# A change to a kernel

A Trainium2 kernel in raw Bass. Each change is traced through the code before it is run; then its result is given, and at the end why.

## The inputs

The reference program's inputs, by name, type and shape:

~~~text
x: float32 [4, 256, 128]
ctx_1024: float32 [4, 512, 128]
L0_attn_W_dq: float32 [64, 128]
L0_attn_W_uq: float32 [128, 64]
L0_attn_W_dkv: float32 [64, 128]
L0_attn_W_uk: float32 [128, 64]
L0_attn_W_uv: float32 [128, 64]
L0_attn_W_o: float32 [128, 128]
L0_xattn_Wq: float32 [128, 128]
L0_xattn_Wkv: float32 [128, 256]
L0_xattn_Wout: float32 [128, 128]
L0_xattn_bout: float32 [128]
L0_ffn_Win: float32 [128, 64]
L0_ffn_bin_: float32 [64]
L0_ffn_W1: float32 [64, 16]
L0_ffn_b1: float32 [64, 16]
L0_ffn_W2: float32 [64, 16]
L0_ffn_b2: float32 [64]
L0_ffn_Wout: float32 [64, 128]
L0_ffn_bout: float32 [128]
~~~

## The kernel

This version passes the check below. Parts that the changes do not touch are left out, as marked.

~~~python
import concourse.bass as bass
from concourse import mybir
from contextlib import ExitStack
F32 = mybir.dt.float32
F32R = mybir.dt.float32r
BF16 = mybir.dt.bfloat16
ALU = mybir.AluOpType
ACT = mybir.ActivationFunctionType
AX = mybir.AxisListType
B, T, C = 4, 256, 128
MEM = 512
NH, HS = 16, 8
KVL = QL = 64
NG, HG = 4, 4
P = 128
QT = T // P
KT2 = (MEM + T) // P
PARTS = 3
SLOTS = 6
STRIP = 32
PAIRS = NH // 2
HALF = P // 2
DATA = SLOTS * HS
ROWS = DATA + PARTS
# ... lines 25 to 28 left out
BANK = 512
FM, FH = 64, 16
FG = FM * FH // P
FS = FM // HG
UNITS = 2 * B
UNIT_ORDER = (0, 1, 2, 3, 4, 5, 6, 7)
ORDER = [(u, g) for u in UNIT_ORDER for g in range(NG)]
STEPS = len(ORDER)
# ... lines 37 to 51 stand in the diff
MLP = ("x2T", "s", "hid", "g", "mo")
LATE = [(("qk", 0), 0), (("qk", 1), 0), (("v1", 0), 1), (("qk", 2), 2), (("v1", 1), 4), (("m", 0), 4), (("vm", 0), 5),
        (("qk", 3), 9), (("m", 1), 9), (("vm", 1), 10), (("m", 2), 17), (("vm", 2), 20), (("m", 3), 26),
        (("vm", 3), 23)]
LATE_STEP = dict(LATE)
COST = {"start": 7500, "s_ahead": 2200, "t_ahead": 1700, "slack": 60, "lat": 200, "switch": 110, "load": 90,
# ... lines 58 to 72 stand in the diff
def group(t):
    return ORDER[t][1]
def kind(t):
    return 1 if unit(t) < B else 2
def s_units(t):
    own = [("own", j, 0) for j in range(HG)]
    return own if kind(t) == 1 else [("mem", 2 * a + r, qt) for a in range(2) for qt in range(QT) for r in range(2)] + own
def key_tiles(t):
    return (0, 1) if kind(t) == 1 else (0, 1, 4, 5, 2, 3)
# ... lines 82 to 87 stand in the diff
    return kind(t) == 2 and own_tile(t, k) is not None
# ... lines 89 to 95 stand in the diff
    return s_units(s[1])[s[2]][1] % 2 if s[0] == "S" else s[3]
def score_cols(s):
    if s[0] == "S":
        return (P + T + T, 3) if masked_before(s) else (MEM, 1)
    cols = 2 * (T if own_tile(s[1], s[2]) != 1 else P)
    return (cols + T, 3) if masked_before(s) else (cols, 2)
def schedule():
    plan, done, on_act = [], {}, set()
# ... lines 104 to 107 left out
    slot_of, before = {}, {}
    NEVER = float("inf")
    chain = []
    pv_order, t_order, spl_order = [], [], []
    mode = ["whole"]
# ... lines 113 to 118 stand in the diff
        if mode_of(s) != mode[0]:
            return max(max(half_free) + COST["switch"], free["pe"] + COST["switch"], r)
        return max(half_free[half_of(s)] if s[0] in ("S", "T") else max(half_free), free["pe"], r)
    def run_pe(s, r, cost):
# ... lines 123 to 135 left out
        cols, matmuls = score_cols(s)
# ... lines 137 to 139 left out
    def ready(s):
        what, n = s[0], s[1]
# ... lines 142 to 145 left out
        if what == "T":
            r = when(("rows", n))
            place = len(t_order)
            if place >= PRING:
                r = max(r, when(("pv",) + t_order[place - PRING][1:3]))
            return r
        if what == "pv":
            r = when(("probs",) + s[1:])
# ... lines 154 to 160 stand in the diff
            return NEVER
        return when(*follows[what](*s[1:]))
    def slot_for(s, start):
# ... lines 164 to 194 left out
    def emit(s):
        plan.append(s)
        what, n = s[0], s[1]
# ... lines 198 to 200 left out
        if what in ("S", "T") or what in MISC:
            r = max(r, take_slot(s, pe_start(s, r)))
        if what in ("S", "T"):
            if what == "T" and s[3]:
                t_order.append(s)
            after_scores(s, run_half(s, r))
        elif what == "pv":
# ... lines 208 to 214 stand in the diff
                end = run("act", end, ACT_COST[what])
                chain.append(("rows", n))
            elif what in SPLIT:
                end = run("dve", run("act", end, ACT_COST[what]) + 60, DVE_COST[what])
                done[("low",) + s] = run(*(("dve", end, DVE_COST["low"]) if low_on_dve(s) else ("pool", end + 60, POOL_COST["low"])))
            elif what in EITHER:
                if max(free["act"], end) + ACT_COST[what] <= max(free["dve"], end) + DVE_COST[what]:
                    on_act.add(s)
                    end = run("act", end, ACT_COST[what])
                else:
                    end = run("dve", end, DVE_COST[what])
            else:
                end = run("dve", end, DVE_COST[what])
# ... lines 228 to 238 left out
            elif what == "hid":
                if s[2] == HG - 1:
                    chain.append(("g", n))
            elif what in ("yT", "x2T", "s", "g"):
# ... lines 243 to 258 stand in the diff
            done[s] = run("pool", end + 60, POOL_COST["rstd"]) + 60
            chain.append(("apply", "ln1", n))
        elif what == "apply":
            done[s] = run("act", r + 60, ACT_COST["apply"]) + 60
# ... lines 263 to 265 left out
    def fill(gap):
        k = min(range(FREE_BANKS), key=lambda k: (free_at[k], -k))
        n = int(min(gap, 4000) * COST["filled"] // COST["fill"])
        if free_at[k] <= free["pe"] and n:
            plan.append(("warm", n, k, holder[k]))
            mode[0] = "whole"
            free["pe"] += n * COST["fill"] + COST["switch"]
# ... lines 273 to 278 stand in the diff
    follows = {"shift": lambda t: [("nmax", t)], "rows": lambda t: [("shift", t)],
# ... lines 280 to 287 stand in the diff
               "x2T": lambda b: [("apply", "wo", b)] + ([("g", b - 1)] if b else []),
               "s": lambda b: [("x2T", b)],
               "hid": lambda b, i: [("s", b)] + ([("mo", b - 1)] if b else []),
               "g": lambda b: [("hid", b, j) for j in range(HG)], "mo": lambda b: [("g", b)]}
    chain += [s for s, _ in LATE]
    maxima = [("S", t, i) for t in range(STEPS) for i in range(len(s_units(t)))]
    exps = [("T", t, k, r) for t in range(STEPS) for k in range(len(key_tiles(t))) for r in range(2)]
    pvs = [("pv", t, k) for t in range(STEPS) for k in range(len(key_tiles(t)))]
# ... lines 296 to 342 left out
def decoder_layer(nc, x_rows, xT, ctxT, w64, wa, wb, biases, out):
    ctx = ExitStack()
    with ctx:
        def sb(name, shape, dt=F32):
            return ctx.enter_context(nc.sbuf_tensor(name, shape, dt))
# ... lines 348 to 352 left out
        wb_sb = sb("wb_sb", [P, WB_COLS])
        fold = sb("fold", [P, 3, P])
        w1 = sb("w1", [P, 3, P])
# ... lines 356 to 360 left out
        minus_half = sb("minus_half", [P, QT])
        bias_sb = sb("bias_sb", [P, 2 * C])
        x_sb = sb("x_sb", [P, B * QT, C])
        xT_sb = sb("xT_sb", [P, B * T])
# ... lines 365 to 372 stand in the diff
        pm1 = sb("pm1", [P, 2, HG, 6])
        pm2 = sb("pm2", [P, 2, HG, 6])
        maxima = sb("maxima", [P, ROWBUFS, QT, HG])
# ... lines 376 to 382 stand in the diff
        stats = sb("stats", [P, QT, 6])
        moments = sb("moments", [P, QT, 2])
        vpe = sb("vpe", [P, QT])
        rstd = sb("rstd", [P, QT])
        minus_mean = sb("minus_mean", [P, QT])
        offset = sb("offset", [P, QT])
        x1b = sb("x1b", [P, B, QT, C])
        x1T = sb("x1T", [P, 2, T])
# ... lines 391 to 398 stand in the diff
        heads = bank(HEADS_BANK)
        w64_in, wa_in, wb_in, bias_in = (sem(n) for n in ("w64_in", "wa_in", "wb_in", "bias_in"))
        x_in, xT_in, xT_rest_in, ctxT_in = sem("x_in"), sem("xT_in"), sem("xT_rest_in"), sem("ctxT_in")
        warm_ready, const_v, neg_zero, neg_ready, ident_ready, unit_ready, pm_ready, heads_zero = (
            sem(n) for n in ("warm_ready", "const_v", "neg_zero", "neg_ready", "ident_ready", "unit_ready", "pm_ready", "heads_zero"))
        qk_ones, km_ones = [sem(f"qk_ones{u}") for u in range(B)], sem("km_ones")
        fold_ready, fold_act, fold_dve = sem("fold_ready"), sem("fold_act"), sem("fold_dve")
# ... lines 406 to 410 left out
        rows_in = [sem(f"rows_in{g}") for g in range(NG)]
        causal_done, pv_done, drained = sem("causal_done"), sem("pv_done"), sem("drained")
        split_ready, split_high, split_left = sem("split_ready"), sem("split_high"), sem("split_left")
        split_mid = [sem(f"split_mid{n}") for n in range(UNITS + B)]
        split_done = [sem(f"split_done{n}") for n in range(UNITS + B)]
        put_done = [sem(f"put_done{n}") for n in range(UNITS + B)]
        qk_in = [sem(f"qk_in{u}") for u in range(UNITS)]
        m_in = [sem(f"m_in{b}") for b in range(B)]
# ... lines 419 to 427 left out
        pv_no = numbered(s for s in plan if s[0] == "pv")
        tile_no = numbered(s[1:3] for s in plan if s[0] == "T" and s[3] == 0)
# ... lines 430 to 437 left out
        split_no = numbered(s for s in plan if s[0] in SPLIT)
        splits = list(split_no)
# ... lines 440 to 447 left out
        def emptied(s):
# ... lines 449 to 452 left out
            if s in split_no:
                return split_left, split_no[s] + 1
            return (act_misc_done, act_no[s] + 1) if s in act_no else (dve_misc_done, dve_no[s] + 1)
# ... lines 456 to 462 stand in the diff
            tile = spl[:, split_no[s] % SPL, :, :]
            if s[0] == "m":
# ... lines 465 to 470 stand in the diff
            what, n = s[0], s[1]
            if what == "x1T":
# ... lines 473 to 481 stand in the diff
            return tile[HALF * r:HALF * r + rows]
        def wb1(name):
            return wb_sb[:, WB[name]:WB[name] + 1]
# ... lines 485 to 487 left out
        def send_rows(engine, t):
            g = group(t)
            for r in range(2):
# ... lines 491 to 496 stand in the diff
            _, mid, low = parts_of(s)
            if s[0] == "m":
                engine.tensor_copy(mid, rest).then_inc(split_mid[i], 1)
            else:
                engine.tensor_copy(mid, rest.rearrange("p (n t) -> p n t", n=2)).then_inc(split_mid[i], 1)
            return rest, mid, low
        @block.sync
        def _(sp):
            sp.dma_start(w64_sb[:, :], w64).then_inc(w64_in, 16)
# ... lines 506 to 553 stand in the diff
                    sp.dma_start(out[b].rearrange("(n p) c -> p n c", p=P), x1[:, b, :, :]).then_inc(stored[b], 16)
            for b in range(B):
                sp.wait_ge(stored[b], 16)
        @block.gpsimd
        def _(pool):
            def ones_under_memory(b):
                ones_under(nc.gpsimd, km[:, b]).then_inc(km_ones, 1)
# ... lines 561 to 563 left out
            for r in range(2):
                rows = half(neg, r, STRIP)
                nc.gpsimd.affine_select(out=rows, in_=rows, compare_op=ALU.is_ge, fill=NEG, base=0,
                                        pattern=[[STRIP, HG], [-1, P]], channel_multiplier=1).then_inc(neg_ready, 1)
                pool.wait_ge(neg_ready, r + 1)
            for r in range(2):
                rows = half(negT, r, STRIP)
                nc.gpsimd.affine_select(out=rows, in_=rows, compare_op=ALU.is_ge, fill=NEG, base=0,
                                        pattern=[[-STRIP, HG], [1, P]], channel_multiplier=-1).then_inc(neg_ready, 1)
                pool.wait_ge(neg_ready, r + 3)
# ... lines 574 to 583 stand in the diff
                    t = s[1]
                    n = step_no[t]
                    pool.wait_ge(combined, n + 1)
                    if n >= ROWBUFS:
                        x = [x for x in step_no if step_no[x] == n - ROWBUFS][0]
                        sem_, value = misc_ready(("shift", x))
# ... lines 590 to 592 left out
                    high, mid, low = (max_s[:, t % ROWBUFS, :, :, k, :] for k in range(PARTS))
# ... lines 594 to 599 left out
                    nc.gpsimd.tensor_sub(low, rest, mid).then_inc(max_split, 1)
# ... lines 601 to 610 left out
                elif s in split_no and not low_on_dve(s):
# ... lines 612 to 615 left out
                    if s[0] == "m":
                        nc.gpsimd.tensor_sub(low, rest, mid).then_inc(split_done[i], 1)
                    else:
                        nc.gpsimd.tensor_sub(low[0], rest[:, 0:T], mid[:, 0, :])
                        nc.gpsimd.tensor_sub(low[1], rest[:, T:], mid[:, 1, :]).then_inc(split_done[i], 1)
                elif s in ln_no:
# ... lines 622 to 627 left out
                    nc.gpsimd.tensor_tensor(rstd[:, :], vpe[:, :], minus_half[:, :], ALU.pow).then_inc(pool_step, 1)
# ... lines 629 to 631 left out
                elif s[0] == "apply" and s[1] != "mo":
                    kind_, b = s[1], s[2]
                    pool.wait_ge(bias_in, 16)
                    pool.wait_ge(x1_ready if kind_ == "ln1" else x2_ready, order_of[kind_][(kind_, b)] + 1)
                    bias = bias_sb[:, 0:C] if kind_ == "ln1" else bias_sb[:, C:2 * C]
                    for i in range(QT):
                        last = nc.gpsimd.tensor_add(x1b[:, b, i, :], x1[:, b, i, :], bias)
                    last.then_inc(x1b_ready if kind_ == "ln1" else x2b_ready, 1)
# ... lines 640 to 649 stand in the diff
            nc.scalar.activation(ident_b[:, :], ident, ACT.Copy).then_inc(ident_ready, 1)
# ... lines 651 to 658 stand in the diff
                    t, k, r = s[1:]
                    ring = tile_no[(t, k)]
                    act.wait_ge(t_ready, t_no[s] + 1)
                    if ring >= PRING:
                        act.wait_ge(pv_done, ring - PRING + 1)
                    cols = T if own_tile(t, k) == 1 else BANK
                    nc.scalar.activation(probs[:, ring % PRING, r, 0:cols], bank_of(s)[:, 0:cols], ACT.Exp,
# ... lines 666 to 676 stand in the diff
                    if i >= SPL:
                        act.wait_ge(put_done[i - SPL], put_size(i - SPL))
                    m = bank_of(s) if what == "m" else bank_of(s).rearrange("p (n t) -> p n t", n=2)
                    nc.scalar.activation(parts_of(s)[0], m, ACT.Copy).then_inc(split_high, 1)
                elif what == "apply":
                    kind_, b = s[1], s[2]
                    act.wait_ge(rstd_ready, ln_no[s[1:]] + 1)
                    for i in range(QT):
# ... lines 685 to 690 stand in the diff
                    send_rows(act, s[1])
                elif s in act_no:
                    act.wait_ge(act_misc_ready, act_no[s] + 1)
                    m = bank_of(s)
                    if what == "shift":
                        t = s[1]
                        if t >= ROWBUFS:
                            act.wait_ge(rows_in[group(t - ROWBUFS)], rows_landed(t - ROWBUFS))
                        last = nc.scalar.activation(shift_rows[:, t % ROWBUFS, :], m[0:PARTS * HG, 0:T], ACT.Copy, scale=-1.0)
                    elif what == "hid":
                        last = nc.scalar.activation(hid[:, 2 * s[2]:2 * s[2] + 2, :].rearrange("p f t -> p (f t)"), m, ACT.Relu)
                    elif what in ("s", "g"):
# ... lines 703 to 708 stand in the diff
        @block.vector
        def _(dve):
# ... lines 711 to 714 left out
                dve.wait_ge(vec_step, steps[0])
            def fold_out(n, dst):
# ... lines 717 to 723 stand in the diff
            fold_out(3, fold[0:KVL, 2, :])
            ones_under(nc.vector, qk[:, 0, :, 1, :]).then_inc(qk_ones[0], 1)
            ones_under(nc.vector, qk[:, 1, :, 1, :]).then_inc(qk_ones[1], 1)
            def res_free(s):
                if ln_no[s]:
                    last = norms[ln_no[s] - 1]
                    dve.wait_ge({"ln1": x1_ready, "wo": x2_ready, "mo": x3_ready}[last[0]], order_of[last[0]][last] + 1)
            def row_moments():
                for i in range(QT):
                    last = nc.vector.bn_stats(stats[:, i, :], res[:, i, :])
# ... lines 734 to 736 left out
                last.then_inc(var_ready, 1)
            for s in plan:
                what = s[0]
                if what == "S":
# ... lines 741 to 749 left out
                    if src == "mem":
                        nc.vector.tensor_reduce(pm[:, place, 1 + 4 * qt:2 + 4 * qt], m, axis=AX.X, op=ALU.max).then_inc(reduced, 1)
# ... lines 752 to 774 left out
                elif what == "ln1":
                    b = s[1]
                    sem_, value = emptied(("norm", b))
                    dve.wait_ge(sem_, value)
                    dve.wait_ge(x_in, 16)
# ... lines 780 to 782 left out
                elif s in dve_no:
                    dve.wait_ge(dve_misc_ready, dve_no[s] + 1)
                    m = bank_of(s)
                    if what == "norm":
# ... lines 787 to 791 left out
                        nc.vector.tensor_tensor(dst, o[:, :, :, 0:HS], sums, ALU.mult).then_inc(dve_misc_done, 1)
                    elif what in ("wo", "mo"):
                        b, n = s[1], ln_no[s]
                        res_free(s)
                        if what == "wo":
                            dve.wait_ge(x1b_ready, order_of["ln1"][("ln1", b)] + 1)
# ... lines 798 to 805 left out
                                                    0.0).then_inc(dve_misc_done, 1)
                    elif what in ("s", "g"):
# ... lines 808 to 813 stand in the diff
        def _(pe):
            ident = wa_sb[:, WA["ident"]:WA["ident"] + P]
            def w64c(name, cols=P):
# ... lines 817 to 823 stand in the diff
                for _ in range(n):
                    nc.tensor.matmul(m[:, 0:T], warm[:, 0:P], warm[:, 0:T], start=True, stop=True)
# ... lines 826 to 843 left out
            pe.wait_ge(fold_act, 3)
            pe.wait_ge(heads_zero, 1)
# ... lines 846 to 907 left out
            for s in plan:
# ... lines 909 to 918 left out
                elif what == "pv":
                    t, k = s[1], s[2]
                    g, u = group(t), unit(t)
                    b, kt = u % B, key_tiles(t)[k]
                    last_stage = ("T", t, k, 1)
# ... lines 924 to 942 stand in the diff
                    m = bank_of(s)
                    if what == "shift":
                        t = s[1]
                        pe.wait_ge(max_split, step_no[t] + 1)
                        for qt in range(QT):
                            parts = max_s[:, t % ROWBUFS, qt].rearrange("p r k a -> p (r k a)")
                            last = nc.tensor.matmul(m[0:PARTS * HG, qt * P:(qt + 1) * P], parts, ident_b[:, :], start=True,
# ... lines 950 to 962 stand in the diff
                            pe.wait_ge(x1_ready, order_of["ln1"][("ln1", b)] + 1)
                            src = x1[:, b]
                        elif what == "yT":
                            wait_misc(("norm", B + b))
                            src = y[:, b % 2]
                        else:
                            pe.wait_ge(x2_ready, order_of["wo"][("wo", b)] + 1)
                            src = x1[:, b]
                        for i in range(QT):
                            last = nc.tensor.transpose(m[:, i * P:(i + 1) * P], src[:, i, :], ident)
                    elif what == "qk":
# ... lines 974 to 977 left out
                        else:
                            wait_misc(("x1T", u - B))
# ... lines 980 to 982 left out
                    elif what == "m":
                        if s[1] == 0:
                            pe.wait_ge(wb_in, 16)
                            pe.wait_ge(ctxT_in, 16)
# ... lines 987 to 1032 left out
                    last.then_inc(sem_, 1)
def kernel(**inputs):
# ... lines 1035 to 1039 left out
    def in_strips(w):
        o = np.zeros((HG, STRIP) + w.shape[1:], f32)
        o[:, 0:FS] = w.reshape((HG, FS) + w.shape[1:])
        return o.reshape((P,) + w.shape[1:])
    x, c = a["x"], a["ctx_1024"]
    dq, uqT = a["attn_W_dq"], a["attn_W_uq"].T
    w1 = np.zeros((HG, STRIP, 2, FS // 2, FH), f32)
    w2 = np.zeros((FS // 2, FH, FG, STRIP), f32)
    for m in range(FM):
        j, i = m // FS, m % FS
        k, n = i // (FS // 2), i % (FS // 2)
# ... lines 1051 to 1056 stand in the diff
        "x_rows": x.reshape(B * T, C),
        "xT": x.reshape(B * T, C).T,
# ... lines 1059 to 1065 stand in the diff
    }
    arrays = {k: np.ascontiguousarray(v) for k, v in arrays.items()}
# ... lines 1068 to 1073 left out
~~~

## The check

Each version is built for the chip and then run in the instruction-level simulator with its race detector on. The run must end, and the outputs must be finite and agree with the reference within bounds. A version can fail by a data race, a semaphore race, a deadlock, NaN or inf, wrong values, a read of memory that it has not written, or a refusal by the build. The simulator fills memory that was never written with NaN and refuses most reads of bytes that still belong to an earlier tile.

## Change 1, to the kernel above

~~~diff
--- before.py
+++ after.py
@@ -37,15 +37,18 @@
 FREE_BANKS = 7
 HEADS_BANK = 7
 PRING = 8
-SPL = 6
+SPL = 5
+V2BUFS = 3
 ROWBUFS = 4
-BLANK_AFTER = (0, 2, 4, 6)
+BLANK_AFTER = (2, 4, 6, 8)
 W64 = {"dq": 0, "uqT": 128, "dkv": 256}
 W64_COLS = 384
 WA = {"uk": 0, "uv": 64, "oT": 128, "ident": 256}
 WA_COLS = 384
 WB = {"q": 0, "k": 128, "v": 256, "out": 384, "win": 512, "fout": 640, "w1": 768, "w2": 1024, "bin": 1280, "b2": 1281}
 WB_COLS = 1284
+VG, VJ = 3 * (HS + 1), 10 * (HS + 1)
+VCOLS = HG * VJ
 EITHER = ("v1", "vm", "v2", "x1T", "yT", "x2T", "s", "hid", "g")
 SPLIT = ("qk", "m")
 MISC = ("shift", "norm", "wo", "mo") + EITHER + SPLIT
@@ -58,15 +61,15 @@
         "window": 0, "borrow": 400, "gap": 500, "fill": 115, "filled": 0.6, "pv_soon": 300, "pv_few": 1,
         "pv_left": 3, "pv_hold": 200, "p_misc": 0.0, "p_late": 1.0, "p_mlp": 0.5, "p_behind": 2.0, "p_pv": 2.2,
         "p_pv_on": 2.5, "p_row": 0.0, "p_switch": 2}
-PE_COST = {"pv": 430, "pv_half": 225, "shift": 120, "norm": 1050, "x1T": 220, "yT": 220, "x2T": 220, "qk": 880,
+PE_COST = {"pv": 430, "pv_half": 225, "shift": 120, "norm": 1000, "x1T": 220, "yT": 220, "x2T": 220, "qk": 880,
            "m": 880, "v1": 900, "vm": 900, "v2": 450, "wo": 450, "s": 430, "hid": 440, "g": 900, "mo": 450}
-ACT_COST = {"T512": 477, "T256": 265, "shift": 264, "drain": 264, "x1T": 264, "yT": 264, "x2T": 264, "qk": 480, "m": 480,
+ACT_COST = {"T512": 477, "T256": 265, "shift": 264, "drain": 480, "x1T": 264, "yT": 264, "x2T": 264, "qk": 480, "m": 480,
             "v1": 480, "vm": 480, "v2": 264, "s": 430, "g": 430, "hid": 480, "rows": 900, "apply": 530}
 DVE_COST = {"S512": 598, "S384": 465, "comb": 95, "norm": 850, "x1T": 340, "yT": 340, "x2T": 340, "qk": 600, "m": 600,
             "v1": 600, "vm": 600, "v2": 340, "s": 400, "g": 400, "hid": 600, "ln1": 1450, "wo": 1450, "mo": 1450,
             "low": 900}
 POOL_COST = {"hilo": 1100, "causal": 600, "rstd": 1320, "after": 870, "low": 1950}
-SP_COST = {"put_qk": 1800, "put_m": 1300, "take_qk": 900, "take_m": 900, "put_lands": 3000, "take_lands": 3500, "rows": 900,
+SP_COST = {"put": 450, "take": 450, "put_lands": 2800, "take_lands": 3000, "rows": 900,
            "rows_land": 2200}
 def unit(t):
     return ORDER[t][0]
@@ -82,6 +85,9 @@
 def own_tile(t, k):
     kt = key_tiles(t)[k] - (0 if kind(t) == 1 else MEM // P)
     return kt if kt >= 0 else None
+def last_pv(u):
+    t = ORDER.index((u, NG - 1))
+    return "pv", t, len(key_tiles(t)) - 1
 def masked_before(s):
     return s_units(s[1])[s[2]][0] == "own" if s[0] == "S" else kind(s[1]) == 1
 def masked_after(t, k):
@@ -89,7 +95,11 @@
 def rows_on_act(t):
     return kind(t) == 1
 def low_on_dve(s):
-    return s == ("qk", 0)
+    return s[0] == "qk" and s[1] < B
+def on_both_queues(s):
+    return s[0] == "qk" and s[1] < 3
+def puts(s):
+    return 4 if s[0] == "qk" else 3
 def mode_of(s):
     return {"S": "tiles", "T": "tiles", "pv": "columns", "shift": "columns", "hid": "strips", "g": "columns"}.get(s[0], "whole")
 def half_of(s):
@@ -113,6 +123,8 @@
     def run(engine, ready, cost):
         free[engine] = max(free[engine], ready) + cost
         return free[engine]
+    def issue(s, r, cost):
+        return max(run("sp", r, cost), run("act", r, cost)) if on_both_queues(s) else run("sp", r, 2 * cost)
     def when(*stages):
         return max((done.get(s, NEVER) for s in stages), default=0)
     def pe_start(s, r):
@@ -154,7 +166,7 @@
             u = unit(n)
             if s[2] == 0:
                 r = max(r, when(*([("v1", u // 2)] if u < B else [("vm", u - B), ("v2", u - B)])))
-            return max(r, when(("drain", n - 1))) if s[2] == 0 and n else r
+            return max(r, when(("drain", n - 1))) if s[2] == 0 and group(n) == 0 and n else r
         if what in ("ln1", "wo", "mo") and any(x[0] == "apply" for x in chain):
             return NEVER
         if what == "mo" and n < B - 1 and ("wo", B - 1) in chain:
@@ -208,7 +220,8 @@
             done[s] = run_pe(s, r, PE_COST["pv_half" if own_tile(n, s[2]) == 1 else "pv"]) + COST["lat"]
             pv_order.append(s)
             if s[2] == len(key_tiles(n)) - 1:
-                chain.append(("drain", n))
+                if group(n) == NG - 1:
+                    chain.append(("drain", n))
         elif what in MISC:
             end = run_pe(s, r, PE_COST[what]) + COST["lat"]
             if what == "shift":
@@ -243,16 +256,15 @@
                 chain.extend({"yT": [("wo", n)], "x2T": [("s", n)], "s": [("hid", n, j) for j in range(HG)], "g": [("mo", n)]}[what])
         elif what == "drain":
             done[s] = run("act", r + 60, ACT_COST["drain"]) + 60
-            if group(n) == NG - 1:
-                chain.append(("norm", unit(n)))
+            chain.append(("norm", unit(n)))
         elif what == "rows":
             done[s] = (run("act", r + 100, ACT_COST["rows"]) if rows_on_act(n) else run("sp", r, SP_COST["rows"])) \
                 + SP_COST["rows_land"]
         elif what == "put":
-            done[s] = run("sp", r, SP_COST["put_" + s[1]]) + SP_COST["put_lands"]
+            done[s] = issue(s[1:], r, SP_COST["put"] * puts(s[1:])) + SP_COST["put_lands"]
             chain.append(("take",) + s[1:])
         elif what == "take":
-            done[s] = done[("q_in" if s[1] == "qk" else "m_in", s[2])] = run("sp", r, SP_COST["take_" + s[1]]) \
+            done[s] = done[("q_in" if s[1] == "qk" else "m_in", s[2])] = issue(s[1:], r, SP_COST["take"]) \
                 + SP_COST["take_lands"]
         elif what == "ln1":
             end = run("dve", r + 60, DVE_COST["ln1"])
@@ -273,6 +285,8 @@
     def spl_free():
         n = len(spl_order) - SPL
         return [("put",) + spl_order[n]] if n >= 0 else []
+    def v2_free(b):
+        return [last_pv(B + b - V2BUFS)] if b >= V2BUFS else []
     def y_free(u):
         at = UNIT_ORDER.index(u) - 2
         return [("yT", UNIT_ORDER[at] - B)] if at >= 0 and UNIT_ORDER[at] >= B else []
@@ -280,8 +294,8 @@
                "drain": lambda t: [("pv", t, len(key_tiles(t)) - 1)] + ([("norm", unit(t - 2 * NG))] if t >= 2 * NG else []),
                "norm": lambda u: [("drain", ORDER.index((u, NG - 1)))] + y_free(u),
                "ln1": lambda b: [("norm", b)], "apply": lambda what, b: [(what, b)],
-               "x1T": lambda b: [("apply", "ln1", b)], "v2": lambda b: [("x1T", b)],
-               "v1": lambda c: [], "vm": lambda b: [],
+               "x1T": lambda b: [("apply", "ln1", b)], "v2": lambda b: [("x1T", b)] + v2_free(b),
+               "v1": lambda c: [], "vm": v2_free,
                "qk": lambda u: ([("x1T", u - B)] if u >= B else []) + spl_free(),
                "m": lambda b: spl_free(), "put": lambda what, n: [("low", what, n)], "take": lambda what, n: [("put", what, n)],
                "yT": lambda b: [("norm", B + b)], "wo": lambda b: [("yT", b)],
@@ -365,8 +379,8 @@
         ctxT_sb = sb("ctxT_sb", [P, B * MEM])
         qk = sb("qk", [P, B, PAIRS, 2, T], BF16)
         km = sb("km", [P, B, PAIRS, MEM], BF16)
-        v1 = sb("v1", [P, B * QT, NH, HS + 1])
-        v2 = sb("v2", [P, B, KT2, NH, HS + 1])
+        v1 = sb("v1", [P, B * QT, VCOLS])
+        v2 = sb("v2", [P, V2BUFS, KT2, VCOLS])
         spl = sb("spl", [P, SPL, 2 * PARTS, T], BF16)
         left = sb("left", [P, SPL, BANK])
         probs = sb("probs", [P, PRING, 2, BANK])
@@ -376,7 +390,7 @@
         max_left = sb("max_left", [P, ROWBUFS, QT, HG])
         max_s = sb("max_s", [P, ROWBUFS, QT, 2, PARTS, 2], BF16)
         shift_rows = sb("shift_rows", [PARTS * HG, ROWBUFS, T], BF16)
-        headsT = sb("headsT", [P, 2 * NG, T])
+        headsT = sb("headsT", [P, 2, 2, T])
         rsum = sb("rsum", [P, 2, QT, NH])
         y = sb("y", [P, 2, QT, C])
         res = sb("res", [P, QT, C])
@@ -391,8 +405,8 @@
         x1 = x_sb.rearrange("p (b q) c -> p b q c", b=B)
         yT, x2T, s_sb, g_sb = (xT_sb[:, n * T:(n + 1) * T] for n in range(4))
         hid = ctxT_sb.rearrange("p (f t) -> p f t", f=FG)
-        scr_qk = nc.dram_tensor("scr_qk", [UNITS, P, SLOTS, 2, T], BF16, kind="Internal").ap()
-        scr_m = nc.dram_tensor("scr_m", [B, P, SLOTS, MEM], BF16, kind="Internal").ap()
+        scr_qk = nc.dram_tensor("scr_qk", [UNITS, 2, SLOTS, HALF, 2, T], BF16, kind="Internal").ap()
+        scr_m = nc.dram_tensor("scr_m", [B, 2, SLOTS, HALF, MEM], BF16, kind="Internal").ap()
         psum = ctx.enter_context(nc.psum_tensor("psum", [P, 8 * BANK], F32))
         def bank(n, banks=1):
             return psum[:, n * BANK:(n + banks) * BANK]
@@ -456,7 +470,7 @@
         def rows_landed(t):
             return 32 * sum(1 for x in range(t + 1) if group(x) == group(t))
         def put_size(i):
-            return 16 * (4 if splits[i][0] == "qk" else 3)
+            return 16 * 2 * puts(splits[i])
         def bank_of(s):
             return bank(bank_of_stage[s])
         def parts_of(s):
@@ -465,6 +479,9 @@
                 third = tile.rearrange("p (n k) t -> p n (k t)", n=PARTS)
                 return third[:, 2, :], third[:, 1, :], third[:, 0, :]
             return tile[:, 0::5, :], tile[:, 2:4, :], (tile[:, 4, :], tile[:, 1, :])
+        def values_of(tiles):
+            heads_ = tiles.rearrange("p n (j c) -> p (n j) c", j=HG)
+            return heads_.rearrange("p n (g c) -> p n g c", c=HS + 1)[:, :, 0::3, :]
         def own_blocks(m):
             return m[:, 0:3 * P].rearrange("p (n c) -> p n c", n=3)
         def copy_out(s, m):
@@ -473,9 +490,15 @@
                 return x1T[:, n % 2, :], m[:, 0:T]
             if what in ("yT", "x2T"):
                 return {"yT": yT, "x2T": x2T}[what], m[:, 0:T]
-            dst = {"v1": v1[:, 4 * n:4 * n + 4] if n < 2 else None, "vm": v2[:, n, 0:4], "v2": v2[:, n, 4:6]}[what]
+            dst = {"v1": v1[:, 4 * n:4 * n + 4] if n < 2 else None, "vm": v2[:, n % V2BUFS, 0:4],
+                   "v2": v2[:, n % V2BUFS, 4:6]}[what]
             cols = dst.shape[1] * P
-            return dst.rearrange("p n h d -> p (n h) d")[:, :, 0:HS], m[:, 0:cols].rearrange("p (n d) -> p n d", d=HS)
+            return values_of(dst)[:, :, :, 0:HS], m[:, 0:cols].rearrange("p (n g d) -> p n g d", g=NG, d=HS)
+        def values_free(engine, s):
+            if s[0] in ("v1", "vm", "v2"):
+                engine.wait_ge(const_v, 1 if s[0] == "v1" else 3)
+                if s[0] != "v1" and s[1] >= V2BUFS:
+                    engine.wait_ge(pv_done, pv_no[last_pv(B + s[1] - V2BUFS)] + 1)
         def strip(tile, j, rows):
             return tile[STRIP * j:STRIP * j + rows]
         def half(tile, r, rows):
@@ -491,6 +514,34 @@
                 rows = PARTS * 2
                 dst = qk[HALF * r + DATA:HALF * r + ROWS, unit(t) % B, 2 * g:2 * g + 2, 0, :]
                 engine.dma_start(dst, shift_rows[rows * r:rows * (r + 1), t % ROWBUFS, :]).then_inc(rows_in[g], 16)
+        def put_half(engine, s, r):
+            what, n = s
+            i = split_no[s]
+            engine.wait_ge(split_done[i], 1)
+            parts = half(spl[:, i % SPL, :, :], r, HALF)
+            if what == "qk":
+                scr = scr_qk[n, r].rearrange("s f a t -> f s a t")
+                engine.dma_start(scr[:, 0:3, :, :], parts).then_inc(put_done[i], 16)
+                engine.dma_start(scr[:, 3:5, 0, :], parts[:, 0:4:2, :]).then_inc(put_done[i], 16)
+                engine.dma_start(scr[:, 3:5, 1, :], parts[:, 3:6:2, :]).then_inc(put_done[i], 16)
+                engine.dma_start(scr[:, 5, :, :], parts[:, 0::5, :]).then_inc(put_done[i], 16)
+            else:
+                scr, third = scr_m[n, r].rearrange("s f t -> f s t"), parts.rearrange("p (n k) t -> p n (k t)", n=PARTS)
+                engine.dma_start(scr[:, 0:3, :], third).then_inc(put_done[i], 16)
+                engine.dma_start(scr[:, 3:5, :], third[:, 1:3, :]).then_inc(put_done[i], 16)
+                engine.dma_start(scr[:, 5, :], third[:, 2, :]).then_inc(put_done[i], 16)
+        def take_half(engine, s, r):
+            what, n = s
+            i = split_no[s]
+            engine.wait_ge(put_done[i], put_size(i))
+            if what == "qk":
+                engine.wait_ge(qk_ones[n % B], 1)
+                src = scr_qk[n, r].rearrange("s (d p) a t -> (s d) (p a t)", p=PAIRS)
+                engine.dma_start(half(qk[:, n % B], r, DATA).rearrange("k p a t -> k (p a t)"), src).then_inc(qk_in[n], 16)
+            else:
+                engine.wait_ge(km_ones, n + 1)
+                src = scr_m[n, r].rearrange("s (d p) t -> (s d) (p t)", p=PAIRS)
+                engine.dma_start(half(km[:, n], r, DATA).rearrange("k p t -> k (p t)"), src).then_inc(m_in[n], 16)
         def low_parts(engine, s):
             i = split_no[s]
             rest = left[:, i % SPL, :]
@@ -506,48 +557,24 @@
             sp.dma_start(wa_sb[:, :], wa).then_inc(wa_in, 16)
             sp.wait_ge(wa_in, 16)
             sp.dma_start(xT_sb[:, T:], xT[:, T:]).then_inc(xT_rest_in, 16)
-            sp.dma_start(wb_sb[:, :], wb).then_inc(wb_in, 16)
             for s in plan:
                 if s[0] == "rows" and not rows_on_act(s[1]):
                     sem_, value = emptied(("shift", s[1]))
                     sp.wait_ge(sem_, value)
                     send_rows(sp, s[1])
                 elif s[0] == "put":
-                    what, n = s[1], s[2]
-                    i = split_no[(what, n)]
-                    sp.wait_ge(split_done[i], 1)
-                    parts = spl[:, i % SPL, :, :]
-                    if what == "qk":
-                        scr = scr_qk[n]
-                        sp.dma_start(scr[:, 0:3, :, :], parts).then_inc(put_done[i], 16)
-                        sp.dma_start(scr[:, 3:5, 0, :], parts[:, 0:4:2, :]).then_inc(put_done[i], 16)
-                        sp.dma_start(scr[:, 3:5, 1, :], parts[:, 3:6:2, :]).then_inc(put_done[i], 16)
-                        sp.dma_start(scr[:, 5, :, :], parts[:, 0::5, :]).then_inc(put_done[i], 16)
-                    else:
-                        scr, third = scr_m[n], parts.rearrange("p (n k) t -> p n (k t)", n=PARTS)
-                        sp.dma_start(scr[:, 0:3, :], third).then_inc(put_done[i], 16)
-                        sp.dma_start(scr[:, 3:5, :], third[:, 1:3, :]).then_inc(put_done[i], 16)
-                        sp.dma_start(scr[:, 5, :], third[:, 2, :]).then_inc(put_done[i], 16)
+                    for r in range(1 if on_both_queues(s[1:]) else 2):
+                        put_half(sp, s[1:], r)
                 elif s[0] == "take":
-                    what, n = s[1], s[2]
-                    i = split_no[(what, n)]
-                    sp.wait_ge(put_done[i], put_size(i))
-                    if what == "qk":
-                        sp.wait_ge(qk_ones[n % B], 1)
-                        src = scr_qk[n].rearrange("(p r d) s a t -> r (d s) p (a t)", p=PAIRS, r=2)
-                        for r in range(2):
-                            dst = half(qk[:, n % B], r, DATA).rearrange("k p a t -> k p (a t)")
-                            sp.dma_start(dst, src[r]).then_inc(qk_in[n], 16)
-                        if i == 1:
-                            sp.dma_start(ctxT_sb[:, :], ctxT).then_inc(ctxT_in, 16)
-                        elif i == 2:
-                            sp.dma_start(x_sb[:, :, :], x_rows.rearrange("(n p) c -> p n c", p=P)).then_inc(x_in, 16)
-                            sp.dma_start(bias_sb[:, :], biases.to_broadcast([P, 2 * C])).then_inc(bias_in, 16)
-                    else:
-                        sp.wait_ge(km_ones, n + 1)
-                        src = scr_m[n].rearrange("(p r d) s t -> r (d s) p t", p=PAIRS, r=2)
-                        for r in range(2):
-                            sp.dma_start(half(km[:, n], r, DATA), src[r]).then_inc(m_in[n], 16)
+                    for r in range(1 if on_both_queues(s[1:]) else 2):
+                        take_half(sp, s[1:], r)
+                    if s[1:] == ("qk", 1):
+                        sp.dma_start(wb_sb[:, :], wb).then_inc(wb_in, 16)
+                    elif s[1:] == ("qk", 2):
+                        sp.dma_start(x_sb[:, :, :], x_rows.rearrange("(n p) c -> p n c", p=P)).then_inc(x_in, 16)
+                        sp.dma_start(bias_sb[:, :], biases.to_broadcast([P, 2 * C])).then_inc(bias_in, 16)
+                    elif s[1:] == ("qk", 3):
+                        sp.dma_start(ctxT_sb[:, :], ctxT).then_inc(ctxT_in, 16)
                 elif s[0] == "apply" and s[1] == "mo":
                     b = s[2]
                     sp.wait_ge(x3_ready, order_of["mo"][("mo", b)] + 1)
@@ -574,10 +601,14 @@
             nc.gpsimd.memset(pm1[:, :, :, :], NEG).then_inc(pm_ready, 1)
             nc.gpsimd.memset(pm2[:, :, :, :], NEG).then_inc(pm_ready, 1)
             ones_under(nc.gpsimd, qk[:, 2, :, 1, :]).then_inc(qk_ones[2], 1)
-            nc.gpsimd.memset(v1[:, :, :, HS], 1.0).then_inc(const_v, 1)
-            nc.gpsimd.memset(v2[:, :, :, :, HS], 1.0).then_inc(const_v, 1)
-            nc.gpsimd.memset(minus_half[:, :], -0.5).then_inc(const_v, 1)
+            nc.gpsimd.memset(v1[:, :, :], 0.0).then_inc(const_v, 1)
+            pool.wait_ge(const_v, 1)
+            nc.gpsimd.memset(values_of(v1)[:, :, :, HS], 1.0).then_inc(const_v, 1)
             ones_under(nc.gpsimd, qk[:, 3, :, 1, :]).then_inc(qk_ones[3], 1)
+            nc.gpsimd.memset(minus_half[:, :], -0.5)
+            nc.gpsimd.memset(v2[:, :, :, :], 0.0).then_inc(const_v, 1)
+            pool.wait_ge(const_v, 3)
+            nc.gpsimd.memset(values_of(v2.rearrange("p b k c -> p (b k) c"))[:, :, :, HS], 1.0).then_inc(const_v, 1)
             steps = 0
             for s in plan:
                 if s[0] == "S" and s == last_of_step[s[1]]:
@@ -640,10 +671,13 @@
         @block.scalar
         def _(act):
             act.dma_start(xT_sb[:, 0:T], xT[:, 0:T]).then_inc(xT_in, 16)
-            def fold_out(n, dst):
+            def by_half(cols):
+                return cols.rearrange("c (r d p) -> c p r d", r=2, p=PAIRS)
+            def fold_features(n, dst):
                 act.wait_ge(fold_ready, n + 1)
-                nc.scalar.activation(dst, bank(n)[:, 0:P], ACT.Copy).then_inc(fold_act, 1)
-            fold_out(1, w1[:, 0, :])
+                nc.scalar.activation(by_half(dst), bank(n)[:, 0:P].rearrange("c (p r d) -> c p r d", r=2, p=PAIRS),
+                                     ACT.Copy).then_inc(fold_act, 1)
+            fold_features(1, w1[:, 0, :])
             act.wait_ge(wa_in, 16)
             act.wait_ge(unit_ready, 1)
             ident = wa_sb[:, WA["ident"]:WA["ident"] + P]
@@ -651,8 +685,10 @@
             for r in range(2):
                 nc.scalar.activation(half(unit_b, r, STRIP), half(ident, r, STRIP)[:, HALF * r:HALF * r + STRIP],
                                      ACT.Copy).then_inc(ident_ready, 1)
-            fold_out(4, w1[:, 1, :])
-            fold_out(5, w1[:, 2, :])
+            fold_features(4, w1[:, 1, :])
+            act.wait_ge(fold_ready, 6)
+            nc.scalar.activation(w1[:, 2, :].rearrange("c (j g d) -> c g j d", j=HG, g=NG),
+                                 bank(5)[:, 0:P].rearrange("c (g j d) -> c g j d", j=HG, g=NG), ACT.Copy).then_inc(fold_act, 1)
             for s in plan:
                 what = s[0]
                 if what == "T":
@@ -666,11 +702,11 @@
                                          scale=SCALE).then_inc(exp_done, 1)
                 elif what == "drain":
                     t = s[1]
-                    act.wait_ge(pv_done, pv_no[("pv", t, len(key_tiles(t)) - 1)] + 1)
+                    act.wait_ge(pv_done, pv_no[last_pv(unit(t))] + 1)
                     if t >= 2 * NG:
                         sem_, value = misc_ready(("norm", unit(t - 2 * NG)))
                         act.wait_ge(sem_, value)
-                    nc.scalar.activation(headsT[:, t % (2 * NG), :], heads[:, 0:T], ACT.Copy).then_inc(drained, 1)
+                    nc.scalar.activation(headsT[:, t // NG % 2].rearrange("p n t -> p (n t)"), heads, ACT.Copy).then_inc(drained, 1)
                 elif s in split_no:
                     i = split_no[s]
                     act.wait_ge(split_ready, i + 1)
@@ -685,6 +721,10 @@
                         last = nc.scalar.activation(x1[:, b, i, :], res[:, i, :], ACT.Identity, bias=offset[:, i:i + 1],
                                                     scale=rstd[:, i:i + 1])
                     last.then_inc({"ln1": x1_ready, "wo": x2_ready, "mo": x3_ready}[kind_], 1)
+                elif what == "put" and on_both_queues(s[1:]):
+                    put_half(act, s[1:], 1)
+                elif what == "take" and on_both_queues(s[1:]):
+                    take_half(act, s[1:], 1)
                 elif what == "rows" and rows_on_act(s[1]):
                     sem_, value = emptied(("shift", s[1]))
                     act.wait_ge(sem_, value)
@@ -703,6 +743,7 @@
                         last = nc.scalar.activation(s_sb if what == "s" else g_sb, m[:, 0:T], ACT.Identity,
                                                     bias=wb1("bin" if what == "s" else "b2"))
                     else:
+                        values_free(act, s)
                         dst, src = copy_out(s, m)
                         last = nc.scalar.activation(dst, src, ACT.Copy)
                     last.then_inc(act_misc_done, 1)
@@ -717,7 +758,7 @@
                 dve.wait_ge(fold_ready, n + 1)
                 nc.vector.tensor_copy(dst, bank(n)[0:dst.shape[0], 0:P]).then_inc(fold_dve, 1)
             nc.vector.memset(warm[:, :], 0.0).then_inc(warm_ready, 1)
-            nc.vector.memset(heads[:, 0:T], 0.0).then_inc(heads_zero, 1)
+            nc.vector.memset(heads, 0.0).then_inc(heads_zero, 1)
             nc.vector.memset(unit_b[:, :], 0.0).then_inc(unit_ready, 1)
             fold_out(0, fold[:, 0, :])
             fold_out(2, fold[0:KVL, 1, :])
@@ -808,6 +849,7 @@
                         nc.vector.tensor_scalar_add(s_sb if what == "s" else g_sb, m[:, 0:T],
                                                     wb1("bin" if what == "s" else "b2")).then_inc(dve_misc_done, 1)
                     else:
+                        values_free(dve, s)
                         dst, src = copy_out(s, m)
                         nc.vector.tensor_copy(dst, src).then_inc(dve_misc_done, 1)
         @block.tensor
@@ -817,7 +859,8 @@
                 return w64_sb[:, W64[name]:W64[name] + cols]
             def wbc(name):
                 return wb_sb[:, WB[name]:WB[name] + P]
-            used_rows = ident.rearrange("p (j r) -> p j r", j=HG)[:, :, 0:HS + 1]
+            used_rows = [ident.rearrange("p (j r) -> p j r", j=HG)[:, :, 0:n * (HS + 1)].rearrange("p j (g r) -> p g j r", g=n)
+                         for n in (NG - 1, 1)]
             def folded(n, lhs, rhs, rows=P):
                 nc.tensor.matmul(bank(n)[0:rows, 0:P], lhs, rhs, start=True, stop=True).then_inc(fold_ready, 1)
             def keep_warm(n, m):
@@ -924,19 +967,24 @@
                     if masked_after(t, k):
                         pe.wait_ge(causal_done, causal_no[last_stage] + 1)
                     pe.wait_ge(exp_done, max(t_no[("T", t, k, r)] for r in range(2)) + 1)
-                    if k == 0 and t:
-                        pe.wait_ge(drained, t)
+                    if k == 0 and g == 0 and t:
+                        pe.wait_ge(drained, t // NG)
                     if k == 0 and g == 0:
-                        pe.wait_ge(const_v, 3)
+                        pe.wait_ge(const_v, 2 if u < B else 4)
                         for x in ([("v1", u // 2)] if u < B else [("vm", b), ("v2", b)]):
                             wait_misc(x)
                     q0 = P if own_tile(t, k) == 1 else 0
                     for j in range(HG):
-                        v = v1[:, b * QT + kt, g * HG + j, :] if u < B else v2[:, b, kt, g * HG + j, :]
+                        v = v1[:, b * QT + kt] if u < B else v2[:, b % V2BUFS, kt]
+                        at = VJ * j + VG * g
+                        end, at = at + HS + 1, at - (HS + 1) * (g if g < NG - 1 else 0)
+                        if k == 0 and g == 0:
+                            end = at + VG
+                        o = heads[STRIP * j:STRIP * j + end - at, (T if g == NG - 1 else 0):][:, q0:T]
                         a, r = j // 2, j % 2
                         weights = probs[:, tile_no[(t, k)] % PRING, r, a * (T - q0):(a + 1) * (T - q0)]
-                        last = nc.tensor.matmul(heads[STRIP * j:STRIP * j + HS + 1, q0:T], v, weights, start=(k == 0),
-                                                stop=(k == len(key_tiles(t)) - 1))
+                        last = nc.tensor.matmul(o, v[:, at:end], weights, start=(k == 0 and g in (0, NG - 1)),
+                                                stop=(k == len(key_tiles(t)) - 1 and g >= NG - 2), skip_group_check=True)
                     last.then_inc(pv_done, 1)
                 elif what in MISC:
                     open_slot(s)
@@ -950,13 +998,13 @@
                                                     stop=True)
                     elif what == "norm":
                         u = s[1]
-                        pe.wait_ge(drained, ORDER.index((u, NG - 1)) + 1)
+                        at = UNIT_ORDER.index(u)
+                        pe.wait_ge(drained, at + 1)
                         for qt in range(QT):
-                            for g in range(NG):
-                                at, cols = ORDER.index((u, g)) % (2 * NG), HG * (HS + 1)
-                                n = qt * NG + g
-                                last = nc.tensor.matmul(m[:, n * cols:(n + 1) * cols], headsT[:, at, qt * P:(qt + 1) * P],
-                                                        used_rows, start=True, stop=True)
+                            for n, cols in ((0, (NG - 1) * HG * (HS + 1)), (1, HG * (HS + 1))):
+                                o = m[:, qt * NH * (HS + 1) + n * (NG - 1) * HG * (HS + 1):][:, 0:cols]
+                                last = nc.tensor.matmul(o, headsT[:, at % 2, n, qt * P:(qt + 1) * P], used_rows[n], start=True,
+                                                        stop=True)
                     elif what in ("x1T", "yT", "x2T"):
                         b = s[1]
                         if what == "x1T":
@@ -1051,6 +1099,9 @@
         w1[j, i, k, n] = a["ffn_W1"][m]
         w1[j, FS, k, n] = a["ffn_b1"][m]
         w2[n, :, 2 * j + k, i] = a["ffn_W2"][m]
+    def features(w):
+        return w.reshape(C, PAIRS, 2, HS).transpose(0, 2, 3, 1).reshape(C, C)
+    wk, wv = a["xattn_Wkv"][:, 0:C], a["xattn_Wkv"][:, C:].reshape(C, NG, HG, HS).transpose(0, 2, 1, 3).reshape(C, C)
     bin_ = in_strips(a["ffn_bin_"][:, None])
     bin_.reshape(HG, STRIP)[:, FS] = 1.0
     arrays = {
@@ -1059,7 +1110,7 @@
         "ctxT": c.reshape(B * MEM, C).T,
         "w64": np.concatenate([dq, uqT, a["attn_W_dkv"]], 1),
         "wa": np.concatenate([a["attn_W_uk"], a["attn_W_uv"], a["attn_W_o"].T, np.eye(P, dtype=f32)], 1),
-        "wb": np.concatenate([a["xattn_Wq"], a["xattn_Wkv"], a["xattn_Wout"], in_strips(a["ffn_Win"].T).T,
+        "wb": np.concatenate([features(a["xattn_Wq"]), features(wk), wv, a["xattn_Wout"], in_strips(a["ffn_Win"].T).T,
                               in_strips(a["ffn_Wout"]), w1.reshape(P, 2 * P), w2.reshape(P, FG * STRIP),
                               bin_, in_strips(a["ffn_b2"][:, None]), np.zeros((P, 2), f32)], 1),
         "biases": np.concatenate([a["xattn_bout"], a["ffn_bout"]])[None, :],
~~~

### Trace

1. Hunks in order.
- Constants: `SPL` 6→5, `V2BUFS = 3`, `BLANK_AFTER` shifted, `VG = 27`, `VJ = 90`, `VCOLS = 360`.
- Costs; `last_pv`, `low_on_dve`, `on_both_queues`, `puts`, `issue`: planning.
- Planner: one `drain` per unit; `vm`/`v2` follow `v2_free`.
- `v1`, `v2` become padded, `v2` a ring of 3; `headsT` is `[P, 2, 2, T]`; `scr_qk`, `scr_m` split by half.
- `put_size` doubles; new `values_of`; `copy_out` re-indexed; new `values_free` (`const_v`, `pv_done`).
- `put_half`, `take_half` (`split_done`, `put_done`, `qk_ones`, `km_ones`, `qk_in`, `m_in`); sync loop; `wb`, `ctxT` loads moved.
- Pool: memsets of `v1`, `v2`, `minus_half`; `const_v` counts.
- ACT: permuted fold copies, whole-bank drain, half puts and takes, `values_free`.
- DVE: whole `heads` memset, `values_free`.
- PE: `used_rows`, `pv` windows and flags, `drained` counts, `norm`.
- Host: feature and value permutations.

2. `const_v` on Pool, counted in order.
- `memset(v1[:, :, :], 0.0).then_inc(const_v, 1)` gives 1.
- After `pool.wait_ge(const_v, 1)`, the ones into `values_of(v1)[:, :, :, HS]` give 2.
- `memset(v2..., 0.0)` gives 3; after `wait_ge(const_v, 3)` the `v2` ones give 4.
- One engine makes all increments.

3. Does `values_free` order the copies after Pool's writes? It waits `const_v >= 1` for `v1` and `>= 3` for `vm`/`v2`, so each copy follows the zero memset but not the ones memset. Do their bytes overlap? `values_of` gives `[p, (n j), g, 9]` at column `90j + 27g`. The copy writes `0:HS`, columns 0..7 of each block; the ones memset writes column 8. For j=0: copy at 0..7, 27..34, 54..61, 81..88; ones at 8, 35, 62, 89. The element sets are disjoint, although the spans interleave. The passing code's copy also wrote `0:HS` beside a memset of column `HS`, but the closing fact is the disjointness. PE reads both after `const_v` 2 or 4 and `wait_misc`. Closed.

4. `minus_half`: it was written with `.then_inc(const_v, 1)` and is now `nc.gpsimd.memset(minus_half[:, :], -0.5)` with no increment. Its reader is Pool's `tensor_tensor(rstd, vpe, minus_half, ALU.pow)`. Is anything between them? The next Pool instruction, the `v2` zero memset, increments to 3, and Pool waits `const_v >= 3` before the plan loop. The Trainium skill, GPSIMD Engine Reference, says each Q7 core works through instructions on its own 16 partitions, that consecutive Pool instructions are no barrier between cores, and that an instruction completes when all eight cores are done. Every core passed its `minus_half` share before its `v2` share, and the reader uses the same partitions on the same core. The cross-core warning does not apply, and the wait on 3 stands between. Closed, less firmly than with an increment of its own.

5. `v2` ring. Batch 3 takes slot `3 % 3 = 0`. Its writers wait `pv_done >= pv_no[last_pv(B + 0)] + 1`, the last reader of slot 0 (unit 4, step 19). `pv_done` counts PE `pv` stages in plan order, so the value is exact. The planner puts `vm 3` after that `pv`, and its `LATE` step 23 is later than 19. The zero gaps and ones are never rewritten. No race and no cycle here.

6. `pv` windows for j=0, with `o` rows `end - at`:
- g=0, k=0: `at = 0`, `end = 27`, 27 rows; block 0 then 18 zero columns; `start=True`.
- g=0, k>0: `end = 9`.
- g=1: `at = 27`, `end = 36`, `at` becomes 18; 18 rows, 9 zero and then the values, landing in rows 9..17.
- g=2: `at = 54`, `end = 63`, `at` becomes 36; columns 36..53 are zero, values land in rows 18..26.
- g=3: `at = 81`, `end = 90`, 9 rows, columns `T:2T`, `start=True` at k=0.
- j=3, g=3: `end = 360 = VCOLS`, in bounds. 27 rows fit a 32-partition strip.

7. Does the second `start` in bank 7 break the first group? The Trainium skill, PSUM — Partial Sum Buffer, says `first_mm` clears the written-bits, not the data, over the bank and the written quadrants, and warns about two open groups. At g=3, k=0 the groups 0..2 have finished if `pv` runs in step order, as `pvs` lists it; the selection lines are left out. Their data stay. At the next unit's g=0, k=0, `own_tile` is 0 or None, so `q0 = 0` and 27 rows × 256 columns are overwritten; later matmuls add. Each j has its own quadrant. The values hold.

8. Drain. ACT copies the whole bank, 512 columns, to `headsT[:, t // NG % 2]`. Rows no matmul writes were zeroed by `memset(heads, 0.0)`, now the whole bank, and PE waits `heads_zero`; ACT follows through `pv_done`. `drained` counts one per unit. At t=4 PE waits `drained >= 1`, at t=16 `>= 4`, at t=28 `>= 7`. `norm` of unit u waits `u + 1` and reads slot `u % 2`. The drain at t=11 reuses slot 0 after `norm` of `unit(3) = 0`. The counts agree.

9. `norm`. `used_rows[0]` has 3×4×9 = 108 columns in order (g, j, r), selecting partition `32j + 9g + r`; `used_rows[1]` gives 36. The output offsets are `qt*144` and `qt*144 + 108`, in total 288 of 512, head order `g*4 + j` as before. The moving operand has three free dims; the Trainium skill does not say whether a matmul's moving operand has a lower limit than the 4-D operand layout. A small build risk stays open.

10. Puts and takes. `put_size` is `16*2*4 = 128` for `qk`: two halves × 4 DMAs × 16. For `m` it is 96 = 2×3×16. The waits are on the full total. Slots 0:3, 3:5, 5 are all written. Each take increments 16 twice, 32 as before. For `qk` 0..2, SP handles half 0 and ACT half 1; both wait 128, and each has issued its puts earlier in plan order. The `spl` reuse wait `put_done[i - SPL]` follows a planned `put` through `spl_free`. Take shapes: `(s d)` = 48 = `DATA` rows, `(p a t)` = 4096, mergeable since `f = d*8 + p` is contiguous above `a t`.

11. Feature order. `features` and `by_half` both put (p, r, d) at `r*64 + d*8 + p`. Rows change from `(d s)` to `(s d)` for q, k and memory alike. The value permutation (g j d)→(j g d) matches `copy_out`'s `(n g d)` with n = (tile, j). Bank 5's copy waits `fold_ready >= 6`, as `fold_out(5)` did, and `fold_act` still reaches 3.

12. Moved loads. `wb` follows the take of `qk 1`, `ctxT` that of `qk 3`. PE waits both at `("m", 0)`. Can PE block on `ctxT_in` before the take of `qk 3` is possible? SP issues `ctxT` only after `put_done` of `qk 3`, which needs PE's `qk 3` matmul. `LATE` gives `("m", 0)` step 4, `("vm", 0)` step 5 and `("qk", 3)` step 9, and `follows["m"]` is only `spl_free()`, with no link to that take. If `m 0` is planned before `qk 3`, PE waits `ctxT_in`, SP waits `split_done` of `qk 3`, and that needs PE to pass `m 0`: a cycle. In the passing code the load followed split 1, planned at step 0. `LATE` is unchanged by the diff, and the chain order also lists `m 0` before `qk 3`. Lines 142 to 145 and 296 to 342 are left out.

13. Weighing. The rings, semaphore counts and layouts close on printed lines. The printed `LATE` steps put `("m", 0)` ahead of `("qk", 3)` on PE, while `ctxT_in` now arrives only after the take of `qk 3`. Given that order the cycle holds on every schedule, which ranks it above the possible `minus_half` report or an operand refusal. The forecast is a deadlock: PE at `wait_ge(ctxT_in, 16)`, SP at the put of `qk 3` or earlier.

Verdict before the run: it deadlocks (chance of passing: 14 in 100).

### Result

The version deadlocked.

~~~text
DeadlockException: Deadlock detected!
simulate(): machine quiescent with 25 timeline(s) still parked — deadlock:
  core 0 I-1987: parked on SemWait { wait: SyncWait { sync_type: semaphore, id: 143, ant_name: Some("split_high"), wait_mode: sem_ge_imm, wait_value: Some(4), wait_reg: None }, receive_overhead_ns: 7 }
  core 0 I-3051: parked on SemWait { wait: SyncWait { sync_type: semaphore, id: 107, ant_name: Some("ctxT_in"), wait_mode: sem_ge_imm, wait_value: Some(16), wait_reg: None }, receive_overhead_ns: 29 }
  core 0 I-346: parked on SemWait { wait: SyncWait { sync_type: semaphore, id: 144, ant_name: Some("split_left"), wait_mode: sem_ge_imm, wait_value: Some(4), wait_reg: None }, receive_overhead_ns: 35 }
[cut]
~~~

## Trying a fix

Step 12 found this cycle. The wait for `ctxT_in` at 16 (I-3051) is PE's at `("m", 0)`; the wait for `split_high` at 4 (I-346 shows `split_left` at 4) likely concerns that fourth split. The list is cut. The load must precede `("m", 0)`: the take of `("qk", 1)` suffices.

~~~diff
--- before.py
+++ after.py
@@ -571,9 +571,8 @@
                     if s[1:] == ("qk", 1):
                         sp.dma_start(wb_sb[:, :], wb).then_inc(wb_in, 16)
+                        sp.dma_start(ctxT_sb[:, :], ctxT).then_inc(ctxT_in, 16)
                     elif s[1:] == ("qk", 2):
                         sp.dma_start(x_sb[:, :, :], x_rows.rearrange("(n p) c -> p n c", p=P)).then_inc(x_in, 16)
                         sp.dma_start(bias_sb[:, :], biases.to_broadcast([P, 2 * C])).then_inc(bias_in, 16)
-                    elif s[1:] == ("qk", 3):
-                        sp.dma_start(ctxT_sb[:, :], ctxT).then_inc(ctxT_in, 16)
                 elif s[0] == "apply" and s[1] == "mo":
                     b = s[2]
~~~

Splits `("qk", 0)` and `("qk", 1)` stand at step 0 and need neither `wb` nor `ctxT`, so SP can issue both loads before PE's waits at `("m", 0)`. Each semaphore still gets 16 once, and no space total changes. The main risk is a second fault that the early stop hid: the value ring, the heads windows, the unsignalled `minus_half` memset or the `hid` overlay on `ctxT_sb`. These closed or rest on left-out lines, so passing is somewhat likelier than not. Chance of passing: 66 in 100.

The patched version passed the check.

The run confirms the cause: with the `ctxT` load at the take of `("qk", 1)` the check passed, though not on a chip. The patch cures the fault and leaves no later one that the check shows. It gives up only the late start of that one load. The branch of `("qk", 2)`, at `LATE` step 2, is another place, not run. That the waits for 4 belong to `("m", 0)` fits its place as the fourth split in `LATE`; the plan itself is not printed. That `("qk", 0)` and `("qk", 1)` need neither load rests on left-out lines; the first run had PE past `wb_in` and at `ctxT_in`, and the pass bears it out.

## Why change 1 failed

The rule comes from the code: each engine walks `for s in plan` in order, and a `wait_ge` holds its stream until the increment arrives. Before the change the load followed `i == 1`, a split at step 0, so nothing behind `("m", 0)` stood in its way. A chip would hang too: the Trainium skill, Debugging Trainium Hangs, lists unsatisfiable semaphore waits as a cause.

The trace in hindsight. Step 12 decided it, by setting the moved `ctxT` load against the `LATE` steps 4 and 9. It rested on left-out planner lines for the order of `m 0` and `qk 3`; the pass after moving only that load bears it out. Step 7 rested on left-out lines for the `pv` order, and the patched version's values passed. SP's parking place in step 13 is not shown. The operand doubt of step 9 is settled for the build, which accepted the kernel. Step 1 is wrong to put `last_pv`, `low_on_dve`, `on_both_queues` and `puts` under planning alone. The engine code calls them too: `low_on_dve` stands in Pool's branch `elif s in split_no and not low_on_dve(s)`, so the change also takes the low parts of `("qk", 1)` to `("qk", 3)` off Pool. No step follows that move; the patched version keeps it and passed. The patched version keeps the `minus_half` memset of step 4 without an increment, and the check did not object.

To carry over. When a load is moved behind a later stage of a planned instruction stream, find each engine's first wait on its semaphore and check that nothing the load's own stream must wait for beforehand, directly or through other engines, stands behind that wait. A step table left unchanged by the move can close a cycle through the waiting engine.
